# A change to a kernel

A Trainium2 kernel in raw Bass. Each change is traced through the code before it is run; then its result is given, and at the end why.

## The inputs

From the reference program:

~~~python
kernel_name = 'mk_conv_preact_d2_conv_nhwc256_r4_dc814e'
~~~

The reference program's inputs, by name, type and shape:

~~~text
x: float32 [32, 32, 32, 64]
L0_conv_q: float32 [2, 16]
L0_conv_Wk: float32 [64, 32]
L0_conv_Wv: float32 [64, 32]
L0_conv_Wmlp: float32 [32, 4]
L0_conv_alpha: float32 []
L0_conv_We: float32 [4, 3, 3, 64, 64]
L0_conv_be: float32 [4, 64]
L1_conv_t_in_w: float32 [256, 64]
L1_conv_t_conv_w: float32 [128, 4]
L1_conv_t_conv_b: float32 [128]
L1_conv_t_xproj_w: float32 [36, 128]
L1_conv_t_dt_w: float32 [128, 4]
L1_conv_t_dt_b: float32 [128]
L1_conv_t_A_log: float32 [128, 16]
L1_conv_t_D: float32 [128]
L1_conv_t_out_w: float32 [64, 128]
L1_conv_d_in_w: float32 [256, 64]
L1_conv_d_conv_w: float32 [128, 4]
L1_conv_d_conv_b: float32 [128]
L1_conv_d_xproj_w: float32 [36, 128]
L1_conv_d_dt_w: float32 [128, 4]
L1_conv_d_dt_b: float32 [128]
L1_conv_d_A_log: float32 [128, 16]
L1_conv_d_D: float32 [128]
L1_conv_d_out_w: float32 [64, 128]
~~~

## The kernel

This version passes the check below. Parts that the changes do not touch are left out, as marked.

~~~python
from contextlib import ExitStack
import concourse.bass as bass
from concourse import mybir
IMAGES, SIDE, CH = 32, 32, 64
HEADS, DIM_HEAD, EXPERTS, STEPS = 2, 16, 4, 3
PIX = SIDE * SIDE // 2
ROWS2 = SIDE // 2
INNER, STATES, TAPS = 128, 16, 4
SEQS = PIX // SIDE
UNITS = IMAGES * 4
MAIN, ANTI = 3 * 128, 3 * 64
PHASES = 2 * STEPS
PAD = TAPS - 1
WIDE = SIDE + PAD
def build(nc, x_in, wk, q, wvT, wmlp, alpha, we, be, mamba_w, out, mid_x, mid_n):
# ... lines 16 to 18 left out
    ctx = ExitStack()
    def sb(name, shape, dt=f32):
        return ctx.enter_context(nc.sbuf_tensor(name, shape, dt))
    def sem(name):
        return ctx.enter_context(nc.semaphore(name))
    with ctx:
        ident = sb("ident", [128, 128])
# ... lines 26 to 75 left out
        with ExitStack() as setup_ctx:
# ... lines 77 to 80 left out
            def _(sp):
                for dst, src in loads:
                    sp.dma_start(dst, src).then_inc(weights_loaded, 16)
                sp.wait_ge(weights_loaded, 16 * len(loads))
            @block.gpsimd
            def _(pool):
# ... lines 87 to 100 left out
            def _(dve):
                nc.vector.memset(wi_cols[0][CH:128, :], 0.0)
                nc.vector.memset(wi_cols[1][0:CH, :], 0.0)
                nc.vector.memset(ident[:], 0.0).then_inc(const_memset, 1)
# ... lines 105 to 134 left out
                nc.vector.tensor_tensor(wk_sb[:], wk_sb[:], q_sb[:], ALU.mult).then_inc(dve_chain, 1)
# ... lines 136 to 153 left out
            def _(act):
# ... lines 155 to 163 left out
            def _(pe):
# ... lines 165 to 179 left out
        stage2(nc, mid_x, norm_rows, out, dict(
            ident=ident, wi_rows=wi_rows, wi_cols=wi_cols, w_rows=w_rows, w_cols=w_cols,
            d_diag=d_diag, wcb=wcb, wbc=wbc, wdt=wdt, wdtb=wdtb, wa=wa, wo=wo))
def stage1(nc, x_in, mid_x, norm_rows, c):
# ... lines 184 to 186 left out
    BODIES = IMAGES // 4
    LINKS = 190
    ctx = ExitStack()
    with ctx:
        def sb(name, shape, dt=f32):
            return ctx.enter_context(nc.sbuf_tensor(name, shape, dt))
        def sem(name):
            return ctx.enter_context(nc.semaphore(name))
# ... lines 195 to 297 left out
        def _(sp):
            fetched, done = (loaded_x, loaded_y), (stored_x, stored_y)
            def fetch_fresh(body):
                for g in range(2):
                    for a in range(2):
                        sp.dma_start(fresh[g][a][:], x_in[4 * body + 2 * g + a]).then_inc((fresh_x, fresh_y)[g], 16)
            def fetch(body, g):
                for a in range(2):
                    sp.dma_start(x0[g][a][:], x_in[4 * body + 2 * g + a]).then_inc(fetched[g], 16)
            def store(body, g):
                sp.wait_ge(x_out, 2 * body + g + 1)
                for a in range(2):
                    sp.dma_start(mid_x[4 * body + 2 * g + a], x1[g][a][:]).then_inc(done[g], 16)
                    sp.dma_start(norm_rows[4 * body + 2 * g + a], xn[g][a][:].rearrange("p j w -> p (j w)")).then_inc(done[g], 16)
            def turn(body):
                for g in range(2):
                    store(body, g)
                    sp.wait_ge(done[g], 64 * body + 64)
# ... lines 316 to 319 left out
            sp.wait_ge(x_norm, 2)
            fetch_fresh(1)
            with sp.Fori(0, BODIES - 2) as i:
                sp.wait_ge(x_norm, 2 * i + 4)
# ... lines 324 to 326 left out
            for g in range(2):
                store(BODIES - 1, g)
                sp.wait_ge(done[g], 64 * BODIES)
        @block.tensor
        def _(pe):
# ... lines 332 to 381 left out
            def slot(i, k, before, after):
                norm = norm_in_phase(i, k, before, after)
                last = (i, k - 1) if k else (i - 1, PHASES - 1)
                last_before = before if k else True
                if k == 0 and before and isinstance(i, int):
                    last_before = i > 1
                runs_conv = k > 0 or before
                if runs_conv:
                    conv_main(*last, 0, last_before)
                swap(i, k)
                if norm:
                    group_mean(norm[0])
                if runs_conv:
                    conv_anti(*last, 0)
                if norm:
                    group_var(norm[0])
                total(i, k)
                if runs_conv:
                    conv_main(*last, 1, last_before)
                    conv_anti(*last, 1)
                if after:
                    score(*((i, k + 1) if k < PHASES - 1 else (i + 1, 0)))
# ... lines 404 to 415 left out
        def _(act):
# ... lines 417 to 428 left out
            def slot(i, k, before, after):
                P = i * PHASES + k
                norm = norm_in_phase(i, k, before, after)
                act.wait_ge(neg_top_ready, P + 1)
                for a in range(2):
                    for n in range(HEADS):
                        ex = nc.scalar.activation(attn[a][:, n, :], p_score[a][:, n, :], ACT.Exp,
                                                  bias=neg_top[:, a, n:n + 1],
                                                  accum_out=parts[:, NP + 2 * a + n:NP + 2 * a + n + 1])
                    ex.then_inc(exp_done, 1)
                act.wait_ge(wexp_in, P + 1)
                nc.scalar.activation(prob[:], logit[:], ACT.Exp, scale=1.0 / 1.5).then_inc(wexp_done, 1)
                if norm:
                    group_root(norm[0])
                if 1 <= k <= PHASES - 2:
                    step_out(i, k - 1)
                act.wait_ge(wsel_ready, P + 1)
                for a in range(2):
                    act.wait_ge(w_ready, 2 * P + a + 1)
                    sc = nc.scalar.mul(mix0[a][:], c["we"][:, 0, :], wsel[:, a, 0:1])
                    if a == 0:
                        sc.then_inc(scaled, 1)
                    sc = nc.scalar.mul(mix1[a][:], c["we"][:, 1, :], wsel[:, a, 1:2])
                    if a == 1:
                        nc.scalar.mul(mix2[:], c["we"][:, 2, :], wsel[:, a, 2:3])
                        sc = nc.scalar.mul(mix3[:], c["we"][:, 3, :], wsel[:, a, 3:4])
                    sc.then_inc(scaled, 1)
                    act.wait_ge(padded_ready, 2 * P + a + 3)
                    nc.scalar.copy(shifted[k % 2][a][0:64, 0:ROWS2 - 1, :], padded[k % 2][a][0:64, 1:, :])
                    nc.scalar.copy(shifted[k % 2][a][64:128, 1:ROWS2, :],
                                   padded[k % 2][a][64:128, :ROWS2 - 1, :]).then_inc(shifted_ready, 1)
# ... lines 460 to 465 left out
        def _(pool):
# ... lines 467 to 473 left out
            def slot(i, k, before, after):
                g, P = k % 2, i * PHASES + k
                pool.wait_ge(w_ready, 2 * P + 2)
                for a in range(2):
                    pool.wait_ge(modul_ready, 2 * P + a + 1)
                    nc.gpsimd.tensor_tensor(padded[g][a][:, :, 1:SIDE + 1],
                                            modul[a][:].rearrange("p (j w) -> p j w", j=ROWS2),
                                            xc[g][a][:].rearrange("p (j w) -> p j w", j=ROWS2),
                                            ALU.mult).then_inc(padded_ready, 1)
                for a in range(2):
                    if a == 0:
                        pool.wait_ge(mix_ready, P + 1)
                        one, other = mix0[0], mix1[0]
                    else:
                        pool.wait_ge(scaled, 3 * P + 3)
                        nc.gpsimd.tensor_tensor(mix0[1][:], mix0[1][:], mix1[1][:], ALU.add).then_inc(mix_paired, 1)
                        nc.gpsimd.tensor_tensor(mix2[:], mix2[:], mix3[:], ALU.add).then_inc(mix_paired, 1)
                        pool.wait_ge(mix_paired, 2 * P + 2)
                        one, other = mix0[1], mix2
                    nc.gpsimd.tensor_tensor(w_main[g][a][:].rearrange("p d c -> p (d c)"), one[:, 0:MAIN],
                                            other[:, 0:MAIN], ALU.add).then_inc(w_main_done, 1)
                    pool.wait_ge(w_main_done, 2 * P + a + 1)
                    for par in range(2):
                        rows, cols = slice(64 * par, 64 * par + 64), slice(64 - 64 * par, 128 - 64 * par)
                        nc.gpsimd.tensor_tensor(
                            w_anti[g][a][rows, :, cols],
                            one[rows, MAIN:].rearrange("p (d c) -> p d c", d=3),
                            other[rows, MAIN:].rearrange("p (d c) -> p d c", d=3),
                            ALU.add).then_inc((w_even_done, w_ready)[par], 1)
                        if par == 0 or a == 0:
                            pool.wait_ge((w_even_done, w_ready)[par], 2 * P + a + 1 + 2 * par)
            each_phase(pool, slot)
        @block.vector
        def _(dve):
# ... lines 508 to 525 left out
            def norm_variance_in(n):
# ... lines 527 to 530 left out
                nc.vector.tensor_tensor(gn[:, 2, :], gn[:, 2, :], moments[:, :, 1], ALU.add).then_inc(gn_var_in, 1)
            def norm_variance(n):
                dve.wait_ge(gn_var, n + 1)
                nc.vector.tensor_scalar(gn[:, 3, :], p_gn[:, P_VAR], 1e-5, None, ALU.add).then_inc(gn_v, 1)
            def norm_apply(n, src, dst, finish):
                dve.wait_ge(gn_rs, n + 1)
                for src_r, dst_r in ((5, 8), (8, 9)):
                    chain(nc.vector.tensor_tensor(gn[:, 6, :], gn[:, src_r, :], gn[:, src_r, :], ALU.mult))
                    chain(nc.vector.tensor_tensor(gn[:, 6, :], gn[:, 6, :], gn[:, 3, :], ALU.mult))
                    chain(nc.vector.tensor_scalar(gn[:, 6, :], gn[:, 6, :], -0.5, 1.5, ALU.mult, ALU.add))
                    chain(nc.vector.tensor_tensor(gn[:, dst_r, :], gn[:, 6, :], gn[:, src_r, :], ALU.mult))
                for a in range(2):
                    to = dst[a][:] if finish is x_norm else dst[a][:, :, PAD:]
                    x = src[a][:] if finish is x_norm else src[a][:].rearrange("p (j w) -> p j w", w=SIDE)
                    o = nc.vector.tensor_scalar(to, x, gn[:, 0, a:a + 1], gn[:, 9, a:a + 1],
                                                ALU.subtract, ALU.mult)
# ... lines 547 to 552 left out
            def step_last(i, g):
                dve.wait_ge((loaded_x, loaded_y)[g], 32 * i + 32)
                k = 2 * (STEPS - 1) + g
                for a in range(2):
                    dve.wait_ge(conv_done, (i * PHASES + k) * 2 + a + 1)
                    o = nc.vector.scalar_tensor_tensor(x1[g][a][:], p_conv[a][:], bias[g][:, a:a + 1], x0[g][a][:],
                                                       ALU.add, ALU.add).then_inc(x1_ready, 1)
                dve.wait_ge(x1_ready, 4 * i + 2 * g + 2)
            def slot(i, k, before, after):
                g, t = k % 2, k // 2
                P = i * PHASES + k
                if k == PHASES - 1 and not isinstance(i, int):
# ... lines 565 to 567 left out
                elif k == PHASES - 1:
                    assert n_links[0] == LINKS, n_links[0]
                    n_links[0], n_links[1] = 0, (BODIES - 1) * LINKS + loop_start[0]
                norm = norm_in_phase(i, k, before, after)
# ... lines 572 to 588 left out
                nc.vector.scalar_tensor_tensor(neg_top[:].rearrange("p a n -> p (a n)"),
                                               top[:].rearrange("p a n -> p (a n)"), -1.0, p_small[:, P_SWAP],
                                               ALU.mult, ALU.min).then_inc(neg_top_ready, 1)
                if 1 <= k <= 2 * (STEPS - 1):
                    chain(nc.vector.scalar_tensor_tensor(allowed[1 - g][:, :, 0:3], rank[:, :, 0:3], 0.5,
                                                         allowed[1 - g][:, :, 0:3], ALU.is_gt, ALU.mult))
                    chain(nc.vector.tensor_scalar(penalty[1 - g][:], allowed[1 - g][:], -1.0, 1e9, ALU.add, ALU.mult))
                if norm:
                    norm_variance_in(number)
                for a in range(2):
                    dve.wait_ge(exp_done, 2 * P + a + 1)
                    for n in range(HEADS):
                        pl = nc.vector.tensor_tensor_reduce(
                            out=scrap[:, n, :], in0=attn[a][:, n, :], in1=xc[g][a][:], scale=1.0, scalar=0.0,
                            op0=ALU.mult, op1=ALU.add, accum_out=pooled[:, 2 * a + n:2 * a + n + 1])
                    chain(pl)
                for a in range(2):
                    pt = nc.vector.tensor_tensor(
                        parts[:, 8 * a:8 * a + 8].rearrange("p (n e) -> p n e", n=HEADS), c["route_w"][:],
                        pooled[:, 2 * a:2 * a + 2].unsqueeze(2).broadcast_to([128, HEADS, EXPERTS]), ALU.mult)
# ... lines 609 to 611 left out
                nc.vector.tensor_scalar(kmap[:], r[:], float(CH * PIX), c["gain"][:, 3:4], ALU.mult, ALU.mult)
                chain(nc.vector.tensor_tensor(
                    logit_n[:].rearrange("p a n e -> p (a n) e"), p_small[:, 16:16 + NP].rearrange("p (m e) -> p m e", e=4),
                    r[:].unsqueeze(2).broadcast_to([128, 4, EXPERTS]), ALU.mult))
                def modulate_0(a):
                    dve.wait_ge(padded_ready, 2 * P + a + 1)
                    linked(nc.vector.tensor_scalar(modul[a][:], attn[a][:, 0, :], kmap[:, 2 * a:2 * a + 1], 1.0,
                                                   ALU.mult, ALU.add))
                def modulate_1(a):
                    nc.vector.scalar_tensor_tensor(modul[a][:], attn[a][:, 1, :], kmap[:, 2 * a + 1:2 * a + 2],
                                                   modul[a][:], ALU.mult, ALU.add).then_inc(modul_ready, 1)
                chain(nc.vector.tensor_tensor(logit[:], logit_n[:, :, 0, :], logit_n[:, :, 1, :], ALU.add),
                      lambda: modulate_0(0))
                chain(nc.vector.scalar_tensor_tensor(logit[:], logit[:], float(CH), allowed[g][:], ALU.mult, ALU.mult),
                      lambda: modulate_0(1))
                chain(nc.vector.tensor_tensor(logit[:], logit[:], penalty[g][:], ALU.add),
                      lambda: modulate_1(0))
                chain(nc.vector.reduce_max(col[:, 0, :], logit[:], X))
                def per_image(j):
                    return col[:, j, :].unsqueeze(2).broadcast_to([128, 2, EXPERTS])
# ... lines 632 to 637 left out
                chain(nc.vector.tensor_tensor(prob[:], prob[:], per_image(2), ALU.mult))
                w_e = prob[:].unsqueeze(3).broadcast_to([128, 2, EXPERTS, EXPERTS])
                w_j = prob[:].unsqueeze(2).broadcast_to([128, 2, EXPERTS, EXPERTS])
                nc.vector.tensor_tensor(above[:], w_j, w_e, ALU.is_gt)
                chain(nc.vector.tensor_tensor(equal[:], w_j, w_e, ALU.is_equal))
                chain(nc.vector.tensor_tensor(equal[:], equal[:],
                                              c["tie"][:].unsqueeze(1).broadcast_to([128, 2, EXPERTS, EXPERTS]), ALU.mult))
                chain(nc.vector.tensor_tensor(above[:], above[:], equal[:], ALU.add))
                chain(nc.vector.reduce_sum(rank[:], above[:], X))
                chain(nc.vector.scalar_tensor_tensor(chosen[:], rank[:], 1.5, prob[:], ALU.is_lt, ALU.mult))
                chain(nc.vector.reduce_sum(col[:, 3, :], chosen[:], X))
                chain(nc.vector.tensor_scalar(col[:, 4, :], col[:, 3, :], 1e-9, None, ALU.add))
                chain(nc.vector.reciprocal(col[:, 5, :], col[:, 4, :]))
                nc.vector.tensor_tensor(wsel[:], chosen[:], per_image(5), ALU.mult).then_inc(wsel_ready, 1)
# ... lines 652 to 656 left out
                chain(nc.vector.tensor_tensor(bias_e[:], wsel[:],
                                              c["be"][:].unsqueeze(1).broadcast_to([128, 2, EXPERTS]), ALU.mult))
# ... lines 659 to 661 left out
                elif k == 0 and before:
                    step_last(i - 1, 1)
                dve.wait_ge(scaled, 3 * P + 1)
                nc.vector.scalar_tensor_tensor(mix0[0][:], c["we"][:, 2, :], wsel[:, 0, 2:3], mix0[0][:],
                                               ALU.mult, ALU.add)
                dve.wait_ge(scaled, 3 * P + 2)
                nc.vector.scalar_tensor_tensor(mix1[0][:], c["we"][:, 3, :], wsel[:, 0, 3:4], mix1[0][:],
                                               ALU.mult, ALU.add).then_inc(mix_ready, 1)
# ... lines 670 to 679 left out
            each_phase(dve, slot)
            group_norm(4 * BODIES - 2, x1[0], xn[0], x_out)
            step_last(BODIES - 1, 1)
            group_norm(4 * BODIES - 1, x1[1], xn[1], x_out)
def stage2(nc, mid_x, norm_rows, out, c):
    f32, bf16 = mybir.dt.float32, mybir.dt.bfloat16
    ACT, ALU = mybir.ActivationFunctionType, mybir.AluOpType
    ident, wi_rows, wi_cols, w_rows, w_cols, d_diag, wcb, wbc, wdt, wdtb, wa, wo = (
        c[k] for k in ("ident", "wi_rows", "wi_cols", "w_rows", "w_cols", "d_diag", "wcb", "wbc", "wdt", "wdtb", "wa", "wo"))
    N = STATES
# ... lines 690 to 705 stand in the diff
    with ctx:
        def sb(name, shape, dt=f32):
            return ctx.enter_context(nc.sbuf_tensor(name, shape, dt))
        def ps(name):
            return ctx.enter_context(nc.psum_tensor(name, [128, 512], f32))
        def sem(name):
            return ctx.enter_context(nc.semaphore(name))
        norm_in = [sb(f"norm_in{h}", [128, SEQS * WIDE]) for h in range(2)]
        resid = sb("resid", [128, PIX])
        rows_out = sb("rows_out", [128, SIDE, ROWS2])
        cols_in = sb("cols_in", [128, SIDE, ROWS2 + 2])
        result = sb("result", [128, ROWS2, SIDE])
        two, four = range(2), range(4)
        gate = [sb(f"gate{n}", [128, PIX]) for n in four]
        xconv = [sb(f"xconv{b}", [128, PIX]) for b in two]
        soft = sb("soft", [128, PIX])
        relu = sb("relu", [128, PIX])
# ... lines 723 to 738 stand in the diff
        out_stored = sem("out_stored")
        conv_done = sem("conv_done")
        z_done = sem("z_done")
        gate_ready = sem("gate_ready")
        xconv_ready = sem("xconv_ready")
        dtraw_done = sem("dtraw_done")
        bc_done = sem("bc_done")
        soft_steps = sem("soft_steps")
        relu_done = sem("relu_done")
        dt_ready = sem("dt_ready")
# ... lines 749 to 756 left out
        pool_drive_done = sem("pool_drive_done")
        drive_moved = sem("drive_moved")
        decay_done = sem("decay_done")
        drive_done = sem("drive_done")
        scan_done = sem("scan_done")
        read_done = sem("read_done")
        y_added = sem("y_added")
        gated_done = sem("gated_done")
        proj_done = sem("proj_done")
        left = sem("left")
        cols_ready = sem("cols_ready")
        decay_zeroed = sem("decay_zeroed")
        def ge(eng, s, value):
            if not isinstance(value, int) or value > 0:
                eng.wait_ge(s, value)
        def gate_of(unit):
            return 2 * unit[0] + unit[1]
        def each_unit(eng, slot):
            first = [(ROWS, v % 2, v // 2) for v in range(4)]
            last = [(COLS, v % 2, IMAGES - 2 + v // 2) for v in range(4)]
            def around(i):
                return [(ROWS, 1, i + 1), (COLS, 0, i), (COLS, 1, i), (ROWS, 0, i + 2), (ROWS, 1, i + 2),
# ... lines 779 to 788 stand in the diff
        block = ctx.enter_context(nc.Block())
        @block.sync
        def _(sp):
            def spread_bc(i, unit, b):
                def at(per, more):
                    return per * unit + more if i is None else 4 * per * i + (per * unit + more)
# ... lines 795 to 806 stand in the diff
            def fetch_norm(image, before):
                for h in two:
                    ge(sp, z_done, before + h)
                    rows = norm_rows[image, CH * h:CH * h + CH, :]
                    sp.dma_start(norm_in[h][0:CH, :], rows).then_inc(norm_loaded[h], 16)
                    sp.dma_start(norm_in[h][CH:128, 1:], rows[:, 0:SEQS * WIDE - 1]).then_inc(norm_loaded[h], 16)
            def store(image):
                sp.wait_ge(left, 4 * image + 6 if not isinstance(image, int) or image < IMAGES - 1 else UNITS)
                sp.dma_start(out[image], result[:].rearrange("p j w -> p (j w)")).then_inc(out_stored, 16)
            def fetch_resid(image):
                sp.wait_ge(out_stored, 16 * image)
                sp.dma_start(resid[:], mid_x[image]).then_inc(resid_loaded, 16)
            sp.wait_ge(padded, 3)
            fetch_norm(0, -1)
            sp.dma_start(resid[:], mid_x[0]).then_inc(resid_loaded, 16)
# ... lines 822 to 827 left out
            with sp.Fori(0, BODIES - 1) as i:
# ... lines 829 to 835 left out
            for n in range(BODIES - 1, IMAGES):
                for v in range(4 if n == BODIES - 1 else 3):
                    if n < IMAGES - 1:
                        spread_bc(None, 4 * n + 5 + v, (v + 1) % 2)
                    if v == 2:
                        store(n)
                        if n < IMAGES - 1:
                            fetch_resid(n + 1)
            sp.wait_ge(out_stored, 16 * IMAGES)
        @block.tensor
        def _(pe):
            def rows_of(half):
                return norm_in[half][:].rearrange("p (q t) -> p q t", t=WIDE)
            def project_conv(u, unit):
                m, half, image = unit
                if m == ROWS:
                    pe.wait_ge(norm_loaded[half], 32 * image + 32)
                else:
                    pe.wait_ge(cols_ready, image + 1)
                ge(pe, left, u - 2)
                ge(pe, rows_copied, u)
                if m == ROWS:
                    for pair in two:
                        mm = nc.tensor.matmul(p_a[:], w_rows[:, pair, :],
                                              rows_of(half)[:, :, PAD - 2 * pair:PAD - 2 * pair + SIDE],
                                              start=(pair == 0), stop=(pair == 1))
                else:
                    for p, terms in ((0, ((0, 0), (1, 1), (2, 2))), (1, ((3, 0), (4, 1)))):
                        for n, shift in terms:
                            mm = nc.tensor.matmul(p_a[:, 256 * p:256 * p + 256], w_cols[:, n, :],
                                                  cols_in[:, HALF * half:HALF * half + HALF, 2 - shift:2 - shift + ROWS2],
                                                  start=(shift == 0), stop=((n, shift) == terms[-1]))
                mm.then_inc(conv_done, 1)
            def project_z(u, unit):
                m, half, _ = unit
                ge(pe, dt_ready, u)
                if m == ROWS:
                    nc.tensor.matmul(p_b[:], wi_rows[0:CH, INNER:], rows_of(half)[0:CH, :, PAD:],
                                     start=True, stop=True).then_inc(z_done, 1)
                else:
                    for p in two:
                        mm = nc.tensor.matmul(p_b[:, 256 * p:256 * p + 256], wi_cols[p][:, INNER:],
                                              cols_in[:, HALF * half:HALF * half + HALF, 2:], start=True, stop=True)
                    mm.then_inc(z_done, 1)
            def project_bc(u, b, unit):
                m = unit[0]
                pe.wait_ge(xconv_ready, u + 1)
                nc.tensor.matmul(p_a[0:2 * N, :], wbc[m][:], xconv[b][:],
                                 start=True, stop=True).then_inc(bc_done, 1)
            def project_dt(u, b, unit):
                m = unit[0]
                pe.wait_ge(xconv_ready, u + 1)
                pe.wait_ge(gate_ready, u + 1)
                nc.tensor.matmul(p_b[:], wdt[m][:], xconv[b][:], start=True, stop=True).then_inc(dtraw_done, 1)
            def sum_dt(u):
                pe.wait_ge(relu_done, u + 1)
                nc.tensor.matmul(p_b[:], ident[:], relu[:], start=True, stop=False)
                pe.wait_ge(soft_steps, 3 * u + 3)
                nc.tensor.matmul(p_b[:], ident[:], soft[:], start=False, stop=True).then_inc(dt_summed, 1)
            def add_skip(u, b, unit):
# ... lines 896 to 903 stand in the diff
                pe.wait_ge(gated_done, u + 1)
                if m == ROWS:
# ... lines 906 to 915 stand in the diff
                    if s == LAG:
                        add_skip(u, b, unit)
                    if s >= LAG:
                        add_state(u, b, s - LAG)
                    elif before:
                        add_state(u - 1, 1 - b, N - LAG + s)
                    if s == AT["project_out"] and before:
                        project_out(u - 1, 1 - b, before, u + 2 if after else UNITS)
                    if s == AT["project_in"] and after:
                        project_conv(u + 1, after)
                    if s == AT["project_z"] and after:
                        project_z(u + 1, after)
                    if s == AT["project_bc"] and after:
                        project_bc(u + 1, 1 - b, after)
                    if s == AT["project_dt"] and after:
                        project_dt(u + 1, 1 - b, after)
                    if s == AT["sum_dt"] and after:
                        sum_dt(u + 1)
            pe.wait_ge(padded, 3)
            project_conv(0, (ROWS, 0, 0))
            project_z(0, (ROWS, 0, 0))
            project_bc(0, 0, (ROWS, 0, 0))
            project_dt(0, 0, (ROWS, 0, 0))
            sum_dt(0)
            each_unit(pe, slot)
            for s in range(N - LAG, N):
                add_state(UNITS - 1, 1, s)
            project_out(UNITS - 1, 1, (COLS, 1, IMAGES - 1), UNITS)
        @block.scalar
        def _(act):
            def in_order(bank, m):
                if m == ROWS:
                    return bank[:].rearrange("p (q t) -> p q t", t=SIDE)
                return bank[:].rearrange("p (r w j) -> p w j r", r=2, w=HALF)
            def same_shape(ap, m):
                if m == ROWS:
                    return ap.rearrange("p (q t) -> p q t", t=SIDE)
                return ap.rearrange("p (w j r) -> p w j r", w=HALF, r=2)
            def silus(u, b, unit):
                m = unit[0]
                act.wait_ge(conv_done, u + 1)
                ge(act, skip_added, u - 1)
                ge(act, dtx_ready, u - 1)
                nc.scalar.activation(same_shape(xconv[b][:], m), in_order(p_a, m), ACT.Silu,
                                     bias=wcb[m][:]).then_inc(xconv_ready, 1)
                act.wait_ge(z_done, u + 1)
                near = isinstance(u, int) and (u < 4 or u >= UNITS - 2)
                ge(act, gated_done, u - 1 if near else u - 3)
                nc.scalar.activation(same_shape(gate[gate_of(unit)][:], m), in_order(p_b, m), ACT.Silu).then_inc(gate_ready, 1)
            def exp_ln_tables():
                nc.scalar.preload_act_table_set("natural_log_exp_and_others")
            def copy_rows(u, b):
                ge(act, rows_stored, 32 * (u - 1))
                act.wait_ge(bc_done, u + 1)
                nc.scalar.copy(bc_rows[b][:], p_a[0:2 * STATES, :]).then_inc(rows_copied, 1)
            def copy_dt(u, b):
                act.wait_ge(dt_summed, u + 1)
                ge(act, decay_done, N * (u - 1))
                nc.scalar.copy(dt[b][:].rearrange("p q t -> p (q t)"), p_b[:]).then_inc(dt_ready, 1)
            def copy_dtx(u, b):
                act.wait_ge(dtx_ready, u + 1)
                ge(act, drive_done, len(BY_DVE) * u)
                nc.scalar.copy(p_dtx[:], dtx[b][:]).then_inc(dtx_copied, 1)
            def soft_step(u, m, k):
                if k == 0:
                    act.wait_ge(dtraw_done, u + 1)
                    ge(act, dt_summed, u)
                    nc.scalar.activation(soft[:], p_b[:], ACT.Abs, bias=wdtb[m][:]).then_inc(soft_steps, 1)
                    nc.scalar.activation(relu[:], p_b[:], ACT.Relu, bias=wdtb[m][:]).then_inc(relu_done, 1)
                elif k == 1:
                    act.wait_ge(soft_steps, 3 * u + 1)
                    nc.scalar.activation(soft[:], soft[:], ACT.Exp, scale=-1.0).then_inc(soft_steps, 1)
                else:
                    act.wait_ge(soft_steps, 3 * u + 2)
                    nc.scalar.activation(soft[:], soft[:], ACT.Ln, bias=1.0).then_inc(soft_steps, 1)
            def leave_rows(u, b, unit):
                _, half, image = unit
                rows = slice(CH * half, CH * half + CH)
                act.wait_ge(proj_done, u + 1)
# ... lines 995 to 1000 stand in the diff
                ge(act, scan_done, N * u + s + 1 - DEEP)
                nc.scalar.activation(decays[s % DEEP][:].rearrange("p (q t) -> p q t", t=SIDE)[:, :, 1:],
                                     dt[b][:, :, 1:], ACT.Exp, scale=wa[m][:, s:s + 1]).then_inc(decay_done, 1)
# ... lines 1004 to 1011 stand in the diff
                        decay(u, b, unit[0], s + AHEAD)
                    elif after:
                        decay(u + 1, 1 - b, after[0], s + AHEAD - N)
                    if s + MOVE_LEAD in BY_POOL:
# ... lines 1016 to 1023 stand in the diff
                    if s == AT["copy_rows"] and after:
                        copy_rows(u + 1, 1 - b)
                    if AT["soft"] <= s < AT["soft"] + 3 and after:
                        soft_step(u + 1, after[0], s - AT["soft"])
                    if s == AT["copy_dt"] and after:
                        copy_dt(u + 1, 1 - b)
                    if s == AT["copy_dtx"] and after:
                        copy_dtx(u + 1, 1 - b)
            act.wait_ge(decay_zeroed, DEEP)
            silus(0, 0, (ROWS, 0, 0))
            exp_ln_tables()
            copy_rows(0, 0)
            for k in range(3):
                soft_step(0, ROWS, k)
            copy_dt(0, 0)
            copy_dtx(0, 0)
            for s in BY_POOL:
                if s < MOVE_LEAD:
                    move_drive(0, s)
# ... lines 1043 to 1055 stand in the diff
                nc.gpsimd.tensor_tensor(dtx[b][:], dt[b][:].rearrange("p q t -> p (q t)"), xconv[b][:],
                                        ALU.mult).then_inc(dtx_ready, 1)
            def make_drive(u, b, s):
                n = BY_POOL.index(s)
# ... lines 1060 to 1075 stand in the diff
            for s in BY_POOL:
                if s < POOL_LEAD:
                    make_drive(0, 0, s)
            each_unit(pool, slot)
# ... lines 1080 to 1125 stand in the diff
                    elif after:
                        make_drive(u + 1, 1 - b, 0)
# ... lines 1128 to 1135 stand in the diff
            for s in range(DEEP):
                nc.vector.memset(decays[s][:], 0.0).then_inc(decay_zeroed, 1)
# ... lines 1138 to 1144 stand in the diff
    from concourse import mybir as mb
    from concourse.bass_utils import run_bass_kernel_spmd as run
    f32 = mb.dt.float32
    nc = bacc.Bacc("TRN2", target_bir_lowering=False, num_devices=1)
    arrays = {}
    def give(name, a):
        a = np.ascontiguousarray(a)
        arrays[name] = a
        return nc.dram_tensor(name, a.shape, f32, kind="ExternalInput").ap()
    def both(a):
# ... lines 1155 to 1175 left out
    for m in "td":
        w = {k: np.asarray(inputs[f"L1_conv_{m}_{k}"]) for k in
# ... lines 1178 to 1192 left out
~~~

## The check

Each version is built for the chip and then run in the instruction-level simulator with its race detector on. The run must end, and the outputs must be finite and agree with the reference within bounds. A version can fail by a data race, a semaphore race, a deadlock, NaN or inf, wrong values, a read of memory that it has not written, or a refusal by the build. The simulator fills memory that was never written with NaN and refuses most reads of bytes that still belong to an earlier tile.

## Change 1, to the kernel above

~~~diff
--- before.py
+++ after.py
@@ -690,16 +690,18 @@
     HALF = SIDE // 2
     ROWS, COLS = 0, 1
     BODIES = IMAGES - 2
+    TURN = 5
     DEEP = 8
-    LAG = 4
+    LAG = 5
     AHEAD = 4
     CHUNK = 2
     CHUNKS = N // CHUNK
-    BY_POOL = (0, 5, 10)
-    BY_DVE = tuple(s for s in range(N) if s not in BY_POOL)
+    PAIRS = N // 2
+    BY_POOL = (0, 8)
+    BY_DVE = tuple(s for s in range(N) if s - s % 2 not in BY_POOL)
     POOL_LEAD = 4
     MOVE_LEAD = 2
-    AT = dict(gated=4, project_out=7, leave_rows=9, leave_cols=9,
+    AT = dict(gated=5, project_out=8, leave=10, hold_rows=1,
               project_in=0, project_z=1, silus=2, project_bc=3, project_dt=3, copy_rows=4, soft=4,
               sum_dt=7, copy_dt=8, dtx=9, copy_dtx=14)
     ctx = ExitStack()
@@ -723,16 +725,16 @@
         dt = [sb(f"dt{b}", [128, SEQS, SIDE]) for b in two]
         dtx = [sb(f"dtx{b}", [128, PIX]) for b in two]
         decays = [sb(f"decays{b}", [128, PIX]) for b in range(DEEP)]
-        state = [sb(f"state{b}", [128, PIX]) for b in four]
+        state = sb("state", [128, DEEP, PIX])
         bc_rows = [sb(f"bc_rows{b}", [2 * STATES, PIX]) for b in two]
         bc_all = sb("bc_all", [128, STATES, 2, PIX])
         bc_scratch = [nc.dram_tensor(f"bc_scratch{b}", (STATES, 2, PIX), f32, kind="Internal").ap() for b in two]
-        pool_drive = [sb(f"pool_drive{b}", [128, PIX]) for b in two]
-        read = [sb(f"read{b}", [128, PIX]) for b in range(DEEP)]
+        pool_drive = [sb(f"pool_drive{b}", [128, 2, PIX]) for b in two]
+        read = sb("read", [128, DEEP, PIX])
         gated = [sb(f"gated{b}", [128, PIX]) for b in two]
         p_a, p_b = ps("p_a"), ps("p_b")
         p_dtx = ps("p_dtx")
-        p_drive = [ps(f"p_drive{b}") for b in four]
+        p_drive = ctx.enter_context(nc.psum_tensor("p_drive", [128, 4, 512], f32))
         p_y = ps("p_y")
         norm_loaded = [sem(f"norm_loaded{h}") for h in two]
         resid_loaded = sem("resid_loaded")
@@ -779,10 +781,11 @@
                         (COLS, 0, i + 1)]
             for v in range(4):
                 slot(v, v % 2, first[v - 1] if v else None, first[v], (first + [(COLS, 0, 0)])[v + 1])
-            with eng.Fori(0, BODIES) as i:
-                units = around(i)
-                for v in range(4):
-                    slot(4 + 4 * i + v, v % 2, units[v], units[v + 1], units[v + 2])
+            with eng.Fori(0, BODIES // TURN) as i:
+                for r in range(TURN):
+                    units = around(TURN * i + r)
+                    for v in range(4):
+                        slot(4 * TURN * i + (4 + 4 * r + v), v % 2, units[v], units[v + 1], units[v + 2])
             for v in range(4):
                 slot(UNITS - 4 + v, v % 2, last[v - 1] if v else (ROWS, 1, IMAGES - 1), last[v],
                      last[v + 1] if v < 3 else None)
@@ -795,12 +798,12 @@
                 sp.wait_ge(rows_copied, at(1, 1))
                 for j in two:
                     if j:
-                        ge(sp, read_done, at(N, CHUNK - N))
+                        ge(sp, read_done, at(PAIRS, 1 - PAIRS))
                     sp.dma_start(bc_scratch[b][:, j, :], bc_rows[b][STATES * j:STATES * j + STATES, :]).then_inc(rows_stored, 16)
                 sp.wait_ge(rows_stored, at(32, 32))
                 for k in range(CHUNKS):
                     if k:
-                        ge(sp, read_done, at(N, CHUNK * (k + 1) - N))
+                        ge(sp, read_done, at(PAIRS, k + 1 - PAIRS))
                     part = bc_scratch[b][CHUNK * k:CHUNK * k + CHUNK].rearrange("s j n -> (s j n)")
                     sp.dma_start(bc_all[:, CHUNK * k:CHUNK * k + CHUNK, :, :].rearrange("p s j n -> p (s j n)"),
                                  part.partition_broadcast(128)).then_inc(bc_loaded[k], 16)
@@ -896,8 +899,8 @@
                 ge(pe, gated_done, u)
                 nc.tensor.matmul(p_y[:], d_diag[unit[0]][:], xconv[b][:], start=True, stop=False).then_inc(skip_added, 1)
             def add_state(u, b, s):
-                pe.wait_ge(read_done, N * u + s + 1)
-                nc.tensor.matmul(p_y[:], ident[:], read[s % DEEP][:], start=False, stop=(s == N - 1)).then_inc(y_added, 1)
+                pe.wait_ge(read_done, PAIRS * u + s // 2 + 1)
+                nc.tensor.matmul(p_y[:], ident[:], read[:, s % DEEP, :], start=False, stop=(s == N - 1)).then_inc(y_added, 1)
             def project_out(u, b, unit, rows_used):
                 m, half, _ = unit
                 pe.wait_ge(rows_copied, rows_used)
@@ -906,10 +909,14 @@
                     mm = nc.tensor.matmul(p_a[CH * half:CH * half + CH, :], wo[0][:], gated[b][:],
                                           start=True, stop=True)
                 else:
+                    pe.wait_ge(resid_loaded, 16 * unit[2] + 16)
+                    nc.tensor.matmul(p_a[:, 0:256], ident[:],
+                                     resid[:].rearrange("p (j w) -> p w j", w=SIDE)[:, HALF * half:HALF * half + HALF, :],
+                                     start=True, stop=False)
                     by_parity = gated[b][:].rearrange("p (n r) -> p n r", r=2)
                     for p in two:
                         mm = nc.tensor.matmul(p_a[CH * p:CH * p + CH, 0:256], wo[1][:], by_parity[:, :, p],
-                                              start=True, stop=True)
+                                              start=False, stop=(p == 1))
                 mm.then_inc(proj_done, 1)
             def slot(u, b, before, unit, after):
                 for s in range(N):
@@ -995,6 +1002,18 @@
                 ge(act, cols_ready, image)
                 nc.scalar.copy(rows_out[rows, :, :].rearrange("p w j -> p j w"),
                                p_a[rows, :].rearrange("p (j w) -> p j w", w=SIDE)).then_inc(left, 1)
+            def leave_cols(u, unit):
+                _, half, image = unit
+                act.wait_ge(proj_done, u + 1)
+                ge(act, out_stored, 16 * image)
+                cols = slice(HALF * half, HALF * half + HALF)
+                nc.scalar.copy(result[:, :, cols].rearrange("p j w -> p w j"),
+                               p_a[:, 0:256].rearrange("p (w j) -> p w j", w=HALF)).then_inc(left, 1)
+            def hold_rows(rows_unit, cols_unit):
+                act.wait_ge(left, rows_unit + 1)
+                if cols_unit is not None:
+                    act.wait_ge(z_done, cols_unit + 1)
+                nc.scalar.copy(cols_in[:, :, 2:], rows_out[:]).then_inc(cols_ready, 1)
             def decay(u, b, m, s):
                 if s == 0:
                     act.wait_ge(dt_ready, u + 1)
@@ -1004,8 +1023,8 @@
             def move_drive(u, s):
                 n = BY_POOL.index(s)
                 act.wait_ge(pool_drive_done, len(BY_POOL) * u + n + 1)
-                ge(act, scan_done, N * u + s - 3)
-                nc.scalar.copy(p_drive[s % 4][:], pool_drive[n % 2][:]).then_inc(drive_moved, 1)
+                ge(act, scan_done, N * u + s - 2)
+                nc.scalar.copy(p_drive[:, s % 4:s % 4 + 2, :], pool_drive[n][:]).then_inc(drive_moved, 1)
             def slot(u, b, before, unit, after):
                 for s in range(N):
                     if s + AHEAD < N:
@@ -1016,8 +1035,15 @@
                         move_drive(u, s + MOVE_LEAD)
                     elif s + MOVE_LEAD - N in BY_POOL and after:
                         move_drive(u + 1, s + MOVE_LEAD - N)
-                    if s == AT["leave_rows"] and before and before[0] == ROWS:
-                        leave_rows(u - 1, 1 - b, before)
+                    if s == AT["hold_rows"] and unit[:2] == (COLS, 1) and not (isinstance(u, int) and u == UNITS - 1):
+                        hold_rows(u - 2, u)
+                    if s == AT["hold_rows"] and isinstance(u, int) and u == 3:
+                        hold_rows(1, None)
+                    if s == AT["leave"] and before:
+                        if before[0] == ROWS:
+                            leave_rows(u - 1, 1 - b, before)
+                        else:
+                            leave_cols(u - 1, before)
                     if s == AT["silus"] and after:
                         silus(u + 1, 1 - b, after)
                         exp_ln_tables()
@@ -1043,13 +1069,15 @@
             for s in range(AHEAD):
                 decay(0, 0, ROWS, s)
             each_unit(act, slot)
+            leave_cols(UNITS - 1, (COLS, 1, IMAGES - 1))
         @block.gpsimd
         def _(pool):
-            def read_state(u, b, s):
+            def read_states(u, b, s):
                 pool.wait_ge(bc_loaded[s // CHUNK], 16 * u + 16)
-                ge(pool, y_added, N * u + s + 1 - DEEP)
-                pool.wait_ge(scan_done, N * u + s + 1)
-                nc.gpsimd.tensor_tensor(read[s % DEEP][:], state[s % 4][:], bc_all[:, s, 1, :], ALU.mult).then_inc(read_done, 1)
+                ge(pool, y_added, N * u + s + 2 - DEEP)
+                pool.wait_ge(scan_done, N * u + s + 2)
+                nc.gpsimd.tensor_tensor(read[:, s % DEEP:s % DEEP + 2, :], state[:, s % DEEP:s % DEEP + 2, :],
+                                        bc_all[:, s:s + 2, 1, :], ALU.mult).then_inc(read_done, 1)
             def make_dtx(u, b):
                 pool.wait_ge(dt_ready, u + 1)
                 ge(pool, dtx_copied, u - 1)
@@ -1060,16 +1088,17 @@
                 pool.wait_ge(bc_loaded[s // CHUNK], 16 * u + 16)
                 if n == 0:
                     pool.wait_ge(dtx_ready, u + 1)
-                ge(pool, drive_moved, len(BY_POOL) * u + n - 1 - (n == 0))
-                nc.gpsimd.tensor_tensor(pool_drive[n % 2][:], dtx[b][:], bc_all[:, s, 0, :],
-                                        ALU.mult).then_inc(pool_drive_done, 1)
+                ge(pool, drive_moved, len(BY_POOL) * (u - 1) + n + 1)
+                nc.gpsimd.tensor_tensor(pool_drive[n][:], dtx[b][:].unsqueeze(1).broadcast_to([128, 2, PIX]),
+                                        bc_all[:, s:s + 2, 0, :], ALU.mult).then_inc(pool_drive_done, 1)
             def slot(u, b, before, unit, after):
                 for s in range(N):
                     if s + POOL_LEAD in BY_POOL:
                         make_drive(u, b, s + POOL_LEAD)
                     elif s + POOL_LEAD - N in BY_POOL and after:
                         make_drive(u + 1, 1 - b, s + POOL_LEAD - N)
-                    read_state(u, b, s)
+                    if s % 2:
+                        read_states(u, b, s - 1)
                     if s == AT["dtx"] and after:
                         make_dtx(u + 1, 1 - b)
             make_dtx(0, 0)
@@ -1080,46 +1109,28 @@
         @block.vector
         def _(dve):
             def make_drive(u, b, s):
-                if s in BY_POOL:
+                if s not in BY_DVE:
                     return
                 if s == BY_DVE[0]:
                     dve.wait_ge(dtx_copied, u + 1)
                 dve.wait_ge(bc_loaded[s // CHUNK], 16 * u + 16)
                 ge(dve, scan_done, N * u + s - 3)
-                nc.vector.tensor_tensor(p_drive[s % 4][:], bc_all[:, s, 0, :], p_dtx[:], ALU.mult).then_inc(drive_done, 1)
+                nc.vector.tensor_tensor(p_drive[:, s % 4, :], bc_all[:, s, 0, :], p_dtx[:], ALU.mult).then_inc(drive_done, 1)
             def scan(u, s):
                 dve.wait_ge(decay_done, N * u + s + 1)
-                if s in BY_POOL:
-                    dve.wait_ge(drive_moved, len(BY_POOL) * u + BY_POOL.index(s) + 1)
+                if s not in BY_DVE:
+                    dve.wait_ge(drive_moved, len(BY_POOL) * u + BY_POOL.index(s - s % 2) + 1)
                 else:
                     dve.wait_ge(drive_done, len(BY_DVE) * u + BY_DVE.index(s) + 1)
-                ge(dve, read_done, N * u + s - 3)
-                nc.vector.tensor_tensor_scan(state[s % 4][:], decays[s % DEEP][:], p_drive[s % 4][:], 0.0,
+                ge(dve, read_done, PAIRS * u + s // 2 + 1 - DEEP // 2)
+                nc.vector.tensor_tensor_scan(state[:, s % DEEP, :], decays[s % DEEP][:], p_drive[:, s % 4, :], 0.0,
                                              ALU.mult, ALU.add).then_inc(scan_done, 1)
             def apply_gate(u, b, unit):
                 dve.wait_ge(y_added, N * u + N)
                 dve.wait_ge(gate_ready, u + 1)
                 ge(dve, proj_done, u - 1)
                 nc.vector.tensor_tensor(gated[b][:], gate[gate_of(unit)][:], p_y[:], ALU.mult).then_inc(gated_done, 1)
-            def leave_cols(u, b, unit):
-                _, half, image = unit
-                dve.wait_ge(proj_done, u + 1)
-                dve.wait_ge(resid_loaded, 16 * image + 16)
-                cols = slice(HALF * half, HALF * half + HALF)
-                nc.vector.tensor_tensor(result[:, :, cols].rearrange("p j w -> p w j"),
-                                        p_a[:, 0:256].rearrange("p (w j) -> p w j", w=HALF),
-                                        resid[:].rearrange("p (j w) -> p w j", w=SIDE)[:, cols, :],
-                                        ALU.add).then_inc(left, 1)
-            def hold_rows(image, rows_unit, cols_unit):
-                dve.wait_ge(left, rows_unit + 1)
-                if cols_unit is not None:
-                    dve.wait_ge(z_done, cols_unit + 1)
-                nc.vector.tensor_copy(cols_in[:, :, 2:], rows_out[:]).then_inc(cols_ready, 1)
             def slot(u, b, before, unit, after):
-                if unit[:2] == (COLS, 1) and not (isinstance(u, int) and u == UNITS - 1):
-                    hold_rows(unit[2] + 1, u - 2, u)
-                if isinstance(u, int) and u == 3:
-                    hold_rows(0, 1, None)
                 for s in range(N):
                     if s + 1 < N:
                         make_drive(u, b, s + 1)
@@ -1128,8 +1139,6 @@
                     scan(u, s)
                     if s == AT["gated"] and before:
                         apply_gate(u - 1, 1 - b, before)
-                    if s == AT["leave_cols"] and before and before[0] == COLS:
-                        leave_cols(u - 1, 1 - b, before)
             for h in two:
                 nc.vector.memset(norm_in[h][:], 0.0).then_inc(padded, 1)
             nc.vector.memset(cols_in[:], 0.0).then_inc(padded, 1)
@@ -1138,7 +1147,6 @@
             make_drive(0, 0, 0)
             each_unit(dve, slot)
             apply_gate(UNITS - 1, 1, (COLS, 1, IMAGES - 1))
-            leave_cols(UNITS - 1, 1, (COLS, 1, IMAGES - 1))
 def kernel(**inputs):
     import numpy as np
     import concourse.bacc as bacc
~~~

### Trace

**Step 1. Hunks in order.**
- Constants: `TURN = 5`, `LAG` 4→5, `PAIRS = 8`, `BY_POOL` (0,5,10)→(0,8), `BY_DVE` now 12 states. `AT`: gated 4→5, project_out 7→8, `leave=10`, `hold_rows=1`; project_dt stays 3, silus stays 2.
- Buffers: `state` and `read` become [128,8,512], `pool_drive` two of [128,2,512], `p_drive` one four-bank PSUM tensor.
- `each_unit`: Fori of 6 trips, five bodies each.
- `spread_bc`: `read_done` counted in pairs.
- PE: `add_state` per pair; `project_out` for COLS adds `resid` through `ident` and accumulates.
- ACT: gains `leave_cols` and `hold_rows`; `move_drive` moves two banks.
- Pool: `read_states` and `make_drive` on pairs.
- DVE: indices follow; `leave_cols` and `hold_rows` removed.

**Step 2. Loop indices.** Body units are `4 * TURN * i + (4 + 4 * r + v)`. With i=0, r=0 the units are 4..7; with i=5, r=4 they are 120..123. The tail starts at `UNITS - 4` = 124. No unit is missed or repeated.

**Step 3. Is a state slot reused early?** `scan` waits `read_done` for `PAIRS * u + s // 2 + 1 - DEEP // 2`. At u=1, s=0 this is 5, so pairs 0..4 of unit 0 are read; slot 0 last held s=8, which is pair 4. At s=7 it is 8, and slot 7 held s=15, pair 7. The wait matches exactly.

**Step 4. Is a read slot reused early?** `ge(pool, y_added, N * u + s + 2 - DEEP)`: at u=1, s=0 this is 10, so states 0..9 of unit 0 are added, and slots 0 and 1 held 8 and 9. This closes.

**Step 5. PSUM drive banks.** `move_drive` at s=0 writes banks 0 and 1 after `scan_done` 16u-2, which is scan 13 of the unit before, the last reader of bank 1. At s=8 it waits for 16u+6, scan 5. A DVE drive for s=12 into bank 0 waits for 16u+9, past scan 8. The eight banks are p_a, p_b, p_dtx, four of p_drive and p_y. The Trainium skill's PSUM page makes same-bank access by two engines an error, and these waits keep DVE and ACT off one bank.

**Step 6. Pool drive buffers.** `drive_moved` at `len(BY_POOL) * (u - 1) + n + 1`: for u=1, n=0 the value is 1, the move of unit 0's n=0. Each buffer belongs to one n, so the count fits.

**Step 7. Removed DVE blocks.** The old `leave_cols` waits were `proj_done` and `resid_loaded`. The first moves to ACT; the second moves to `project_out`, where `resid` is now read. `result` reuse has `ge(act, out_stored, 16 * image)`. `hold_rows` keeps `left` and `z_done`. At slot 3, s=1 it needs `left` 2, which ACT itself made in slot 2 at s=10. PE at slot 3, s=0 waits `cols_ready` 1, and ACT's two decays before the copy need only scans of unit 2, so no cycle arises there.

**Step 8. Accumulating output.** The `ident` matmul with `start=True` covers 128 partitions by 256 columns, so all four quadrants are cleared and set; the two `wo` matmuls then add on disjoint partition halves. The operands are fp32 SBUF, the output PSUM. The sum is the intended residual plus projection.

**Step 9. LAG against the unmoved PE work.** In a PE slot, s < LAG runs `add_state(u - 1, 1 - b, N - LAG + s)`. With LAG=5, s=0..4 gives states 11,12,13,14,15, so state 15 of the previous unit is now added at s=4. With LAG=4 it was added at s=3, printed before the projections of that step. `project_bc` and `project_dt` still stand at s=3. Does `project_dt` need anything that follows state 15?

`project_dt` holds `pe.wait_ge(gate_ready, u + 1)`. `gate_ready` comes from the second activation of `silus`, preceded by `ge(act, gated_done, u - 1 if near else u - 3)`, where `near` is true for int units below 4 or at least 126.

**Step 10. Slot 0.** It has no `before`. `silus(1)` has near true and value 0, so no wait is emitted. `project_dt(1)` gets `gate_ready` 2. Slot 0 adds states 0..10 of unit 0 at s=5..15.

**Step 11. Slot 1.**
- PE s=0..3 adds states 11..14 of unit 0, giving `y_added` 15. At s=0 and s=1 it issues `project_conv(2)` and `project_z(2)`.
- ACT s=2 runs `silus(2)`. The first activation completes and raises `xconv_ready` to 3. The second waits for `gated_done` >= 1.
- `gated_done` 1 comes from DVE's `apply_gate(0)` at slot 1, s=5, which opens with `dve.wait_ge(y_added, N * u + N)`, that is 16.
- PE s=3: `project_bc(2)` passes on `xconv_ready` 3, then `project_dt(2)` waits for `gate_ready` >= 3, which is that second activation.
- `y_added` 16 is PE's `add_state(0, 1 - b, 15)` at s=4, behind the blocked `project_dt(2)` on the same in-order queue.

**Step 12. Can another increment break it?** `gate_ready` has one source, the `silus` activation. `gated_done` has one source, `apply_gate`, first run for unit 0 in slot 1. `y_added` is raised only by `add_state`: 11 in slot 0 plus four at s=0..3 make 15. Nothing supplies the sixteenth. The cycle PE → ACT → DVE → PE holds on every schedule.

**Step 13. Is it confined to the edges?** In the middle `near` is false and `silus(u+1)` asks for `gated_done` u-2, so the loop itself would not lock. Near units at the end, 126 and 127, would meet the same cycle in slots 125 and 126. Slot 1 comes first.

**Step 14. Weighing.** The pair indexing, banks, residual path and moved copies close. No printed operand looks illegal and no printed access is met unordered before slot 1. The forecast is a certain hang in slot 1: `project_dt(2)` waits for a gate that waits for `y_added` 16, which PE would issue one step later.

Verdict before the run: it deadlocks (chance of passing: 3 in 100).

### Result

The version deadlocked.

~~~text
DeadlockException: Deadlock detected!
simulate(): machine quiescent with 44 timeline(s) still parked — deadlock:
  core 0 I-10941: parked on SemWait { wait: SyncWait { sync_type: semaphore, id: 184, ant_name: Some("y_added"), wait_mode: sem_ge_imm, wait_value: Some(16), wait_reg: None }, receive_overhead_ns: 11 }
  core 0 I-3489: parked on SemWait { wait: SyncWait { sync_type: semaphore, id: 166, ant_name: Some("rows_copied"), wait_mode: sem_ge_imm, wait_value: Some(3), wait_reg: None }, receive_overhead_ns: 0 }
  core 0 I-3982: parked on SemWait { wait: SyncWait { sync_type: semaphore, id: 156, ant_name: Some("gate_ready"), wait_mode: sem_ge_imm, wait_value: Some(3), wait_reg: None }, receive_overhead_ns: 29 }
[cut]
~~~

## Trying a fix

Step 11 found this cycle. I-10941 is parked on `y_added` 16 and I-3982 on `gate_ready` 3; the rest is cut. A repair must put state 15 before `project_dt`. Setting `project_dt=4` does so while keeping `LAG = 5`, and covers step 13's later slots.

~~~diff
--- before.py
+++ after.py
@@ -703,5 +703,5 @@
     MOVE_LEAD = 2
     AT = dict(gated=5, project_out=8, leave=10, hold_rows=1,
-              project_in=0, project_z=1, silus=2, project_bc=3, project_dt=3, copy_rows=4, soft=4,
+              project_in=0, project_z=1, silus=2, project_bc=3, project_dt=4, copy_rows=4, soft=4,
               sum_dt=7, copy_dt=8, dtx=9, copy_dtx=14)
     ctx = ExitStack()
~~~

At s=4 the PE code issues `add_state` for state 15 before `project_dt`. DVE can reach `apply_gate` at s=5, since ACT has issued decays through 6 before `silus` blocks. `soft_step` at s=4 then receives `dtraw_done`, ahead of `sum_dt` at s=7. No count or buffer changes. The remaining risk is a fault hidden by the early hang, above all the residual group whose first half has no `stop`, or a wait in left-out SP lines. Chance of passing: 82 in 100.

The patched version stopped with an error in the simulator.

~~~text
RuntimeError: Attempt to read from psum tensor p_a but that data is in the middle of an accumulation group. 
~~~

### A second try, on top of the first

The deadlock is gone, and a fault that it hid now shows. The message names `p_a`, read in the middle of an accumulation group; it gives no instruction. In `project_out` for COLS, the `ident` matmul opens all 128 partitions of 256 columns with `start=True, stop=False`. The `wo` matmul at p=0 writes partitions 0 to 63 with `stop=(p == 1)`, which is false; p=1 closes only partitions 64 to 127. `leave_cols` then waits for `proj_done` and copies all partitions, half of them still open. The added `stop=(p == 1)` set this off. Each half needs its own closing matmul, so `stop=True` belongs on both; `start=False` stays, so the residual is kept. The other printed groups on `p_a`, `p_b` and `p_y` end with a stop over the range that they opened.

~~~diff
--- before.py
+++ after.py
@@ -917,5 +917,5 @@
                     for p in two:
                         mm = nc.tensor.matmul(p_a[CH * p:CH * p + CH, 0:256], wo[1][:], by_parity[:, :, p],
-                                              start=False, stop=(p == 1))
+                                              start=False, stop=True)
                 mm.then_inc(proj_done, 1)
             def slot(u, b, before, unit, after):
~~~

Both `wo` matmuls now end their own 64 partitions, and together they cover what `ident` opened, so `leave_cols` should read closed data. Neither uses `start=True`, so the residual is still added to. The risk is that the simulator closes the whole bank at the first stop and objects to the second matmul; the message after a final stop at p=1 speaks against that. Later faults in the loop remain possible. Chance of passing: 85 in 100.

The patched version passed the check.

The run confirms both edits together; the first alone failed, the second was not run alone, and the patched version was not run on a chip. The first try left one printed line of the deadlock message unnamed: the wait for `rows_copied` 3 is for `copy_rows(2)`, which stands behind the blocked `silus(2)` on ACT. `project_dt=4` cures the cycle and keeps `LAG = 5`. It gives up issuing `project_dt` one step earlier in every unit that has an `after`. The first try's "must" was too strict: the `near` wait in `silus` is another place to mend, but units 2, 3, 126 and 127 each share a gate buffer with the unit two before, so both ends would need separate buffers before that wait is loosened. `stop=True` closes the group without changing its sums, so that edit only meets the simulator's check; `project_dt=4` is the one that removes a fault which a chip would meet.

## Why change 1 failed

Each engine meets its waits in program order, so work that a wait depends on, through other engines too, must not stand behind it in the same queue. The rule is in the code. With `LAG = 4`, state 15 was added at s = 3, printed ahead of `project_dt`, which kept the same wait safe. A chip's engines would hang on these semaphores too (not run).

The second fault has its own rule, which comes from the simulator: for matmuls issued as in this kernel, every partition range that `start` opens has to be closed by a `stop` before another engine reads it. Before the change each COLS matmul opened and closed its own half. On trn2 the Trainium skill's PSUM page gives `last_mm` no observable effect, so a chip would compute the same sums with either flag (not run).

The trace in hindsight. Steps 9 to 12 decided it: their count of 11 + 4 = 15 additions before `project_dt(2)` holds. Step 13's later cycle, in slots 125 and 126, also recounts, since `silus(126)` waits for `gated_done` 125. No run reached it unpatched, and the patched version, which keeps that wait, passes those slots. Step 8 is right about the bits and the sum, but it did not look at `stop`, and step 14 took the residual path as closed.

To carry over. When a lag constant moves the last accumulation of one unit to a later step, list the waits on the same engine's queue that now precede it and follow each to its source, with the special-cased first and last units done by hand. When one matmul opens a range that several others finish, check that their stops together cover all of it.
